# A change to a kernel

A Trainium2 kernel in raw Bass. Each change is traced through the code before it is run; then its result is given, and at the end why.

## The inputs

The reference program's inputs, by name, type and shape:

~~~text
L0_attn_x: float32 [1, 1024, 512]
L0_attn_Wq: float32 [4096, 512]
L0_attn_Wk: float32 [1024, 512]
L0_attn_Wv: float32 [1024, 512]
L0_attn_Wo: float32 [512, 4096]
L0_attn_q_norm_w: float32 [128]
L0_attn_k_norm_w: float32 [128]
L0_ffn_gate_w: int32 [512, 1792]
L0_ffn_gate_z: int32 [4, 1792]
L0_ffn_gate_s: float32 [4, 1792]
L0_ffn_up_w: int32 [512, 1792]
L0_ffn_up_z: int32 [4, 1792]
L0_ffn_up_s: float32 [4, 1792]
L0_ffn_down_w: int32 [1792, 512]
L0_ffn_down_z: int32 [14, 512]
L0_ffn_down_s: float32 [14, 512]
~~~

## The kernel

This version passes the check below. Parts that the changes do not touch are left out, as marked.

~~~python
from contextlib import ExitStack
import numpy as np
import concourse.bass as bass
from concourse import mybir
F32 = mybir.dt.float32
F32R = mybir.dt.float32r
I32 = mybir.dt.int32
ALU = mybir.AluOpType
ACT = mybir.ActivationFunctionType
P = 128
TOK, DM = 1024, 512
HEADS, GROUPS, HD = 32, 8, 128
PER = HEADS // GROUPS
HID = 1792
QT = TOK // P
KT = DM // P
IT = HID // P
CH = 512
NC = TOK // CH
CT = CH // P
LN_EPS, RMS_EPS = 1e-5, 1e-6
MASKED = -1e30
ROW = 512
TILES = list(range(QT - 1, -1, -1))
# ... lines 25 to 31 left out
PT_COLS = 2048 + 1664 + 4 * STEP + STEP
# ... lines 33 to 38 left out
def parts(t):
    return [(0, 4), (4, t - 3)] if t >= CT else [(0, t + 1)]
LOTS = [(t, n) for t in TILES for n in range(len(parts(t)))]
PARTS = ["ss0"] + LOTS[:LOTS.index((3, 0))] + ["ss1"] + LOTS[LOTS.index((3, 0)):]
LN_PARTS = QT + 1
assert len(PARTS) % 2 == 0
def place_in_head(h, key):
    i = PARTS.index(key)
    return i - 1 if isinstance(h, int) and h == HEADS - 1 and i > PARTS.index("ss1") else i
def part_no(h, key):
    return LN_PARTS + len(PARTS) * h + place_in_head(h, key)
def hi_no(h, key):
# ... lines 51 to 57 stand in the diff
        nx = (j + 1) % PER
# ... lines 59 to 65 stand in the diff
EPI = ["w1", "w3", "v0_0", "w5", "w7", "w0", "w2", "w4", "w6"]
def split_by_act(name):
    return name[0] in "vq"
class Places:
    def __init__(self, kind, g=None):
        self.order = {"pro": PRO, "first": FIRST, "steady": STEADY, "last": LAST, "epi": EPI}[kind]
        hi = lambda names: sum(map(split_by_act, names))
        a, b = len(PRO), hi(PRO)
        if kind == "pro":
            self.a, self.b, self.parity = 0, 0, 0
            return
        if kind == "first":
            self.a, self.b, self.parity = a, b, a % 2
            return
        a, b = a + len(FIRST), b + hi(FIRST)
        self.parity = a % 2
        if kind == "epi":
            self.a, self.b = a + len(STEADY) * (GROUPS - 2) + len(LAST), b + hi(STEADY) * (GROUPS - 2) + hi(LAST)
            self.parity = self.a % 2
            return
        n, m = len(STEADY), hi(STEADY)
        self.a, self.b = g * n + (a - n), g * m + (b - m)
    def n(self, name, more=1):
        return self.a + (self.order.index(name) + more)
    def hi(self, name):
        i = self.order.index(name)
        return self.b + sum(map(split_by_act, self.order[:i + 1]))
    def bank(self, name):
        return (self.parity + self.order.index(name)) % 2
assert len(STEADY) % 2 == 0
def f(ap):
    return ap.bitcast(F32)
# ... lines 98 to 101 left out
def attention(nc, stack, keep, x, wq, wkv, wo, slopes, qkw, mats, down_sc):
    sb = lambda n, shape, dt=F32: stack.enter_context(nc.sbuf_tensor(n, shape, dt))
    sem = lambda n: stack.enter_context(nc.semaphore(n))
    xh, xl, s_acc = keep["xh"], keep["xl"], keep["s"]
    xs = s_acc[:, :].rearrange("p (i n) -> p i n", i=QT)
    sT = s_acc[:, :].rearrange("p (m n) -> p m n", m=KT)
    pt_h, pt_l = sb("pt_h", [P, PT_COLS], F32R), sb("pt_l", [P, PT_COLS], F32R)
    oT_h, oT_l = sb("oT_h", [P, PER, TOK], F32R), sb("oT_l", [P, PER, TOK], F32R)
    kT_h, kT_l = sb("kT_h", [P, TOK], F32R), sb("kT_l", [P, TOK], F32R)
# ... lines 111 to 113 left out
    wkv_h, wkv_l = (keep[n][:, :].rearrange("p (k w) -> p k w", w=2 * HD) for n in ("w0_h", "w0_l"))
    wo_h, wo_l = sb("wo_h", [P, PER, DM], F32R), sb("wo_l", [P, PER, DM], F32R)
    wq_in, wo_in = sb("wq_in", [P, KT, HD]), sb("wo_in", [P, DM])
    kv = keep["stage"][:, 0:QT * 2 * HD].rearrange("p (k w) -> p k w", w=2 * HD)
    wkv_in = keep["stage"][:, QT * 2 * HD:].rearrange("p (k w) -> p k w", w=2 * HD)
# ... lines 119 to 122 left out
    ident = sb("ident", [P, P])
    sl = sb("sl", [P, HEADS])
    qk_w = sb("qk_w", [P, 2])
    qk = sb("qk", [P, 1])
    cst = sb("cst", [P, 3])
    stats = sb("stats", [P, QT, 6])
    mv = sb("mv", [P, QT, 2])
    var_e = sb("var_e", [P, QT])
    rstd = sb("rstd", [P, QT])
    kss, kms, kinv = sb("kss", [P, QT]), sb("kms", [P, QT]), sb("kinv", [P, QT])
    ssum = sb("ssum", [P, QT])
    ms, root, inv, ninv, coef = (sb(n, [P, QT]) for n in ("ms", "root", "inv", "ninv", "coef"))
    low, rsum, rinv = sb("low", [P, QT]), sb("rsum", [P, QT]), sb("rinv", [P, QT])
    S = [stack.enter_context(nc.psum_tensor(f"S{n}", [P, 2 * CH], F32)) for n in range(2)]
    T = [stack.enter_context(nc.psum_tensor(f"T{n}", [P, CH], F32)) for n in range(2)]
    O = [stack.enter_context(nc.psum_tensor(f"O{n}", [P, CH], F32)) for n in range(2)]
    LN_BANKS = [T[0][:, :], T[1][:, :]] + [S[n // 2][:, n % 2 * CH:(n % 2 + 1) * CH] for n in range(4)]
    x_in = [sem(f"x_in{i}") for i in range(QT)]
    tab_in = sem("tab_in")
    wq_ld, wkv_ld, wo_ld = sem("wq_ld"), sem("wkv_ld"), sem("wo_ld")
# ... lines 143 to 149 stand in the diff
        sem("kss_ready"), sem("kms_ready"), sem("kinv_ready"), sem("kn_ready"), sem("v_ready"))
    kt_ready, kt_hi, kt_lo = sem("kt_ready"), sem("kt_hi"), sem("kt_lo")
    ms_ready = sem("ms_ready")
    root_ready, coef_ready = sem("root_ready"), sem("coef_ready")
    bias_ready, scores_ready, logits_ready = sem("bias_ready"), sem("scores_ready"), sem("logits_ready")
    exps_ready, rinv_ready, probs_ready = sem("exps_ready"), sem("rinv_ready"), sem("probs_ready")
    wq_hi, wkv_hi, wo_hi, v_hi_done = sem("wq_hi"), sem("wkv_hi"), sem("wo_hi"), sem("v_hi_done")
    SETUP = 6
    ffn_in, ffn_f = staging(keep["stage"])
    slot = {"gate": slice(0, CH), "up": slice(CH, 2 * CH)}
    ffn_ld, ffn_diff, ffn_scaled, ffn_hi, ffn_ready = (
        {k: keep[f"{k}_{n}"] for k in ffn_in} for n in ("ld", "diff", "scaled", "w_hi", "w_ready"))
# ... lines 162 to 164 left out
    def pt_lot(pt, t, n):
        k0, m = parts(t)[n]
        c, ql = t // CT, t % CT
        if k0 == 0 and c == 1:
            return pt[:, 0:4 * CH].rearrange("p (k w) -> p k w", w=CH)[:, :, ql * P:(ql + 1) * P]
        a = DIAG[c] + ql * P
        return pt[:, a:a + m * STEP].rearrange("p (k w) -> p k w", w=STEP)[:, :, 0:P]
    block = stack.enter_context(nc.Block())
    @block.sync
# ... lines 174 to 181 stand in the diff
        sp.dma_start(wo_in[:, :], wo[0]).then_inc(wo_ld, 16)
        sp.dma_start(keep["dsc"][:, :, :], down_sc).then_inc(keep["dsc_in"], 16)
        def group(g, last=False):
            for j in range(PER):
# ... lines 186 to 195 stand in the diff
                    sp.dma_start(wq_in[:, :, :], wq[h + 1]).then_inc(wq_ld, 16)
                    sp.wait_ge(wo_split, h + 1)
                    sp.dma_start(wo_in[:, :], wo[h + 1]).then_inc(wo_ld, 16)
        def ffn_load(i):
            for k, (w_i, z_i, s_i) in ffn_in.items():
                w, z, s = (m[i] for m in mats[k])
                sp.dma_start(w_i, w).then_inc(ffn_ld[k], 16)
                sp.dma_start(z_i, z.to_broadcast([P, CH])).then_inc(ffn_ld[k], 16)
                sp.dma_start(s_i, s.to_broadcast([P, CH])).then_inc(ffn_ld[k], 16)
        group(0)
        for g in range(1, GROUPS - 1):
            group(g)
        group(GROUPS - 1, last=True)
        for k in ffn_in:
            sp.wait_ge(ffn_ready[k], 1)
        ffn_load(1)
    @block.gpsimd
    def _(pool):
        g_ = nc.gpsimd
        g_.memset(cst[:, 0:1], -0.5).then_inc(setup, 1)
        g_.memset(cst[:, 1:2], 0.5).then_inc(setup, 1)
        g_.memset(cst[:, 2:3], -1.0).then_inc(setup, 1)
        g_.memset(ident[:, :], 0.0).then_inc(setup, 1)
# ... lines 219 to 221 left out
        g_.affine_select(out=ident[:, :], in_=ident[:, :], compare_op=ALU.not_equal, fill=1.0, base=0,
                         pattern=[[-1, P]], channel_multiplier=1).then_inc(setup, 1)
        g_.affine_select(out=rel[:, :], in_=rel[:, :], compare_op=ALU.is_ge, fill=MASKED, base=TOK - P,
                         pattern=[[-1, TOK]], channel_multiplier=1).then_inc(setup, 1)
        for c in range(NC):
            a, _, _ = pt_range(c, CT * c + 3)
            for pt in (pt_h, pt_l):
                g_.memset(f(pt[:, a:a + P]), 0.0).then_inc(setup, 1)
        def lo_part(lo, src, hi, hi_done, done, n):
            pool.wait_ge(hi_done, n + 1)
            g_.tensor_tensor(lo, src, f(hi), ALU.subtract).then_inc(done, 1)
# ... lines 233 to 239 stand in the diff
            cs = slice(c * CT, (c + 1) * CT)
# ... lines 241 to 250 stand in the diff
        def bias(h, idx):
            t = TILES[idx]
            c = t // CT
            pool.wait_ge(coef_ready, h * 4 + (2 - c) * 2)
            if idx < 4:
                if not (isinstance(h, int) and h == 0):
                    prev = TILES[idx + 4]
                    pool.wait_ge(tr_ready, part_no(h - 1, last_lot(prev)) + 1)
            else:
                prev = TILES[idx - 4]
                pool.wait_ge(tr_ready, part_no(h, last_lot(prev)) + 1)
# ... lines 262 to 288 stand in the diff
            at = Places(kind, g)
            last = kind == "last"
            for j in range(PER):
                h = g * PER + j
# ... lines 293 to 299 stand in the diff
                    wq_lo(h + 1)
                norms(h, 0)
                if j == 0:
# ... lines 303 to 308 stand in the diff
                        pool.wait_ge(ffn_diff[k], 1)
                        g_.tensor_tensor(ffn_f[k], ffn_f[k], ffn_in[k][2], ALU.mult).then_inc(ffn_scaled[k], 1)
                if last and j == 3:
                    for k in ffn_in:
                        pool.wait_ge(ffn_hi[k], 1)
                        g_.tensor_tensor(keep["w0_l"][:, slot[k]], ffn_f[k], f(keep["w0_h"][:, slot[k]]),
# ... lines 315 to 321 stand in the diff
                    bias(h + 1, 1)
        group(0, "first")
        for g in range(1, GROUPS - 1):
            group(g, "steady")
        group(GROUPS - 1, "last")
    @block.scalar
    def _(act):
        a_ = nc.scalar
        def lot(h, t, n):
            m = parts(t)[n][1]
            act.wait_ge(tr_ready, part_no(h, (t, n)) + 1)
            bank = T[place_in_head(h, (t, n)) % 2]
            a_.activation(pt_lot(pt_h, t, n), bank[:, 0:m * P].rearrange("p (k w) -> p k w", w=P),
                          ACT.Copy).then_inc(tr_hi, 1)
# ... lines 336 to 343 left out
        def q_hi(at, name):
# ... lines 345 to 347 left out
            a_.activation(sq[:, cs], O[at.bank(name)][:, :], ACT.Square).then_inc(out_hi, 1)
        def v_hi(at, name, j):
            cs = slice(CH * (name[1] == "1"), CH * (name[1] == "1") + CH)
            act.wait_ge(out_ready, at.n(name))
            a_.activation(oT_h[:, j, cs], O[at.bank(name)][:, :], ACT.Copy).then_inc(out_hi, 1)
        def k_squares(at, names, g):
            for name in names:
                act.wait_ge(out_free, at.n(name))
                for k in (2 * int(name[2]), 2 * int(name[2]) + 1):
                    if not (isinstance(g, int) and g * QT + k == 0):
                        act.wait_ge(kss_ready, g * QT + k)
                    a_.activation(junk[:, :], kv[:, k, 0:HD], ACT.Square,
                                  accum_out=kss[:, k:k + 1]).then_inc(kss_ready, 1)
        def wq_hi_part(h):
            act.wait_ge(wq_ld, h * 16 + 16)
            a_.activation(wq_h[:, :, :], wq_in[:, :, :], ACT.Copy).then_inc(wq_hi, 1)
# ... lines 364 to 386 stand in the diff
                prev = not (kind == "first" and j == 0)
                if prev:
                    lots(h - 1, 1)
# ... lines 390 to 398 stand in the diff
                if prev:
                    v_hi(at, f"v0_{j}", (j - 1) % PER)
                lots(h, 7)
                wo_hi_part(h, j)
                if more:
                    wq_hi_part(h + 1)
                exp(h, 2)
                lots(h, 6)
                if j == 0:
                    a_.activation(v_h[:, :, :], kv[:, :, HD:2 * HD], ACT.Copy).then_inc(v_hi_done, 1)
# ... lines 409 to 424 left out
                if kind == "last" and j == 2:
                    for k in ffn_in:
                        act.wait_ge(ffn_scaled[k], 1)
                        a_.activation(keep["w0_h"][:, slot[k]], ffn_f[k], ACT.Copy).then_inc(ffn_hi[k], 1)
        group(0, "first")
        for g in range(1, GROUPS - 1):
            group(g, "steady")
        group(GROUPS - 1, "last")
        lots(HEADS - 1, 1)
        lots(HEADS - 1, 0)
        v_hi(Places("epi"), "v0_0", PER - 1)
    @block.vector
    def _(dve):
        v_ = nc.vector
        def ln_stats(tiles):
# ... lines 440 to 475 stand in the diff
            bank = T[place_in_head(h, (t, n)) % 2]
            v_.tensor_tensor(pt_lot(pt_l, t, n), bank[:, 0:m * P].rearrange("p (k w) -> p k w", w=P),
                             f(pt_lot(pt_h, t, n)), ALU.subtract).then_inc(tr_lo, 1)
        def lots(h, t):
            for n in range(len(parts(t))):
                lot(h, t, n)
        def logits(h, idx):
            t = TILES[idx]
            n = h * QT + (idx + 1)
            dve.compute_val(n)
            dve.wait_ge(setup, SETUP + 5)
            dve.wait_ge(bias_ready, n)
            dve.wait_ge(scores_ready, n)
            v_.tensor_tensor_reduce(out=pbuf(idx, t), in0=S[idx % 2][:, BASE[t]:BASE[t] + (t + 1) * P],
                                    in1=pbuf(idx, t), scale=ninv[:, t:t + 1], scalar=3e38, op0=ALU.add,
                                    op1=ALU.min, accum_out=low[:, idx:idx + 1]).then_inc(logits_ready, 1)
        def normalise(h, idx):
            dve.wait_ge(exps_ready, h * QT + (idx + 1))
            v_.reciprocal(rinv[:, idx:idx + 1], rsum[:, idx:idx + 1]).then_inc(rinv_ready, 1)
# ... lines 495 to 498 left out
        def q_lo(at, name):
            cs = slice(CH * (name[2] == "1"), CH * (name[2] == "1") + CH)
            dve.wait_ge(out_hi, at.hi(name))
            v_.tensor_tensor(q_l[:, cs], O[at.bank(name)][:, :], f(q_h[:, cs]), ALU.subtract).then_inc(out_free, 1)
        def v_lo(at, name, j):
            cs = slice(CH * (name[1] == "1"), CH * (name[1] == "1") + CH)
            dve.wait_ge(out_hi, at.hi(name))
            v_.tensor_tensor(oT_l[:, j, cs], O[at.bank(name)][:, :], f(oT_h[:, j, cs]),
                             ALU.subtract).then_inc(out_free, 1)
        def mean_sq(h, c, part, bank):
            cs = slice(c * CT, (c + 1) * CT)
            n = h * 2 + (2 - c)
            dve.wait_ge(tr_ready, part + 1)
            v_.tensor_reduce(out=ssum[:, cs], in_=bank[:, :].rearrange("p (k w) -> p k w", w=P),
                             axis=mybir.AxisListType.X, op=ALU.add).then_inc(tr_lo, 1)
            dve.wait_ge(tr_lo, part + 1)
            v_.tensor_scalar(ms[:, cs], ssum[:, cs], HD * RMS_EPS, None, ALU.add).then_inc(ms_ready, 1)
        def kv_copy(at, names, g):
            for name in names:
                k = 2 * int(name[2])
                dve.wait_ge(v_ready, g)
# ... lines 520 to 554 stand in the diff
                more = not (last and j == PER - 1)
                prev = not (kind == "first" and j == 0)
                w = not (kind == "first" and j < 2)
                unit = 4 * (j % 2)
                if prev and j > 0:
                    normalise(h - 1, 7)
                if j > 0:
                    logits(h, 0)
                if prev:
                    lots(h - 1, 1)
                    lots(h - 1, 0)
                if j > 0:
# ... lines 567 to 572 stand in the diff
                    logits(h, 1)
                if j == 0:
                    normalise(h, 0)
                mean_sq(h, 0, part_no(h, "ss0"), T[0])
                normalise(h, 1)
                if prev:
                    v_lo(at, f"v0_{j}", (j - 1) % PER)
                lot(h, 7, 0)
# ... lines 581 to 621 stand in the diff
                        dve.wait_ge(ffn_ld[k], 48)
                        v_.tensor_tensor(ffn_f[k], w_i, z_i, ALU.subtract).then_inc(ffn_diff[k], 1)
        group(0, "first")
        for g in range(1, GROUPS - 1):
            group(g, "steady")
        group(GROUPS - 1, "last")
        epi = Places("epi")
        normalise(HEADS - 1, 7)
        project(epi, "w1", 1)
        lots(HEADS - 1, 1)
        project(epi, "w3", 3)
        lots(HEADS - 1, 0)
        v_lo(epi, "v0_0", PER - 1)
# ... lines 635 to 637 left out
    def _(pe):
        mm = nc.tensor.matmul
        def products(out, terms, between=None, done=0):
            n = 0
            for ah, al, bh, bl in terms:
                for a, b in ((ah, bh), (ah, bl), (al, bh)):
                    ins = mm(out, a, b, start=(n == 0), stop=(n == 3 * len(terms) - 1))
# ... lines 645 to 653 left out
        def lot(h, t, n):
# ... lines 655 to 659 left out
            bank = T[place_in_head(h, (t, n)) % 2]
            for k in range(m):
                ins = nc.tensor.transpose(bank[:, k * P:(k + 1) * P],
# ... lines 663 to 667 left out
        def scores(h, idx):
            t = TILES[idx]
            if not (isinstance(h, int) and h == 0 and idx < 2):
                pe.wait_ge(logits_ready, h * QT + (idx - 1))
            bank = S[idx % 2]
            qs = slice(t * P, (t + 1) * P)
            cuts = CUTS[t]
            for q, last in ((q_h, False), (q_l, True)):
                for k0, w in cuts:
                    out = bank[:, BASE[t] + k0:BASE[t] + k0 + w]
                    if not last:
                        mm(out, q[:, qs], kT_h[:, k0:k0 + w], start=True, stop=False)
                        mm(out, q[:, qs], kT_l[:, k0:k0 + w], start=False, stop=False)
                    else:
                        ins = mm(out, q[:, qs], kT_h[:, k0:k0 + w], start=False, stop=True)
            ins.then_inc(scores_ready, 1)
        def values(at, name, h, wait, between=None):
# ... lines 685 to 691 left out
            for kt in range(n):
                a, w, q0 = pt_range(c, kt)
                o = out[:, q0:q0 + w]
                for i, (v, pt) in enumerate(((v_h, pt_h), (v_h, pt_l), (v_l, pt_h))):
                    ins = mm(o, v[:, kt, :], pt[:, a:a + w], start=(kt + i == 0), stop=(kt == n - 1 and i == 2))
                    for work in (between or {}).get(3 * kt + i + 1, ()):
                        work()
            ins.then_inc(out_ready, 1)
        def q_proj(at, name, h, between=None):
            c = int(name[2])
            out = take(at, name)
            pe.wait_ge(wq_split, h + 1)
            cs = slice(c * CH, (c + 1) * CH)
            products(out[:, :], [(wq_h[:, k, :], wq_l[:, k, :], xh[:, k, cs], xl[:, k, cs]) for k in range(KT)],
                     between).then_inc(out_ready, 1)
        def squares(hi, c, part, bank):
            pe.wait_ge(out_hi, hi)
            pe.wait_ge(tr_lo, part - 1)
            for k in range(CT):
                a = (c * CT + k) * P
                ins = nc.tensor.transpose(bank[:, k * P:(k + 1) * P], sq[:, a:a + P], ident[:, :])
# ... lines 713 to 732 stand in the diff
            pe.wait_ge(wo_split, h0 + 2)
            pe.wait_ge(out_free, outputs)
# ... lines 735 to 764 stand in the diff
                more = not (last and j == PER - 1)
                prev = not (kind == "first" and j == 0)
                def w_unit(n, h=h, j=j):
                    if kind == "first" and j < 2:
                        return
                    project(at, f"w{n}_{j}", 4 * (j % 2) + n, h - 2 - j % 2, 0 if j >= 2 else 2,
                            at.n(f"v0_{j - j % 2}"))
                if j > 0:
                    scores(h, 0)
                if prev:
                    lots(h - 1, 1)
                if j > 0:
# ... lines 777 to 785 stand in the diff
                if prev:
                    values(at, f"v0_{j}", h - 1, None, {9: [squares0]})
                else:
                    squares0()
                lots(h, 7)
                scores(h, 2)
# ... lines 792 to 795 left out
                scores(h, 3)
                lot(h, 5, 0)
                if more:
                    q_proj(at, f"qc1_{nx}", h + 1, {6: [lambda h=h: lot(h, 5, 1)]})
# ... lines 800 to 802 left out
                scores(h, 4)
                lot(h, 4, 0)
                if more:
                    w_unit(2)
                lot(h, 4, 1)
# ... lines 808 to 814 stand in the diff
                scores(h, 6)
                lots(h, 3)
                values(at, f"v1_{j}", h, g + 1 if j == 0 else None, {12: [lambda h=h: lots(h, 2)]})
                w_unit(3)
                scores(h, 7)
        group(0, "first")
        for g in range(1, GROUPS - 1):
            group(g, "steady")
        group(GROUPS - 1, "last")
        epi = Places("epi")
        v1_split = Places("last", GROUPS - 1).n(f"v1_{PER - 1}")
        def last_unit(name):
            unit = int(name[1])
# ... lines 828 to 835 left out
def ffn(nc, stack, keep, xT, mats, outT):
    sb = lambda n, shape, dt=F32: stack.enter_context(nc.sbuf_tensor(n, shape, dt))
    sem = lambda n: stack.enter_context(nc.semaphore(n))
    xh, xl = keep["xh"], keep["xl"]
# ... lines 840 to 862 left out
    POOL_UNITS = 6
# ... lines 864 to 876 left out
    def _(sp):
        def load(k, i, first=False):
# ... lines 879 to 898 left out
    def _(pool):
        g_ = nc.gpsimd
        def scale(k, i):
# ... lines 902 to 911 left out
        def step(i, b, first=False, last=False):
# ... lines 913 to 926 left out
        step(0, 0, first=True)
# ... lines 928 to 939 left out
    def _(act):
        a_ = nc.scalar
        def weights(k, i, b, wait=None):
# ... lines 943 to 952 left out
        def step(i, b, first=False, last=False):
# ... lines 954 to 977 left out
        step(0, 0, first=True)
# ... lines 979 to 987 left out
    def _(dve):
        v_ = nc.vector
        def hidden(i, c, first=False):
# ... lines 991 to 995 left out
        def add(i, units):
            for u in units:
                m, c = UNIT[u]
                dst = yT[:, m, c * CH:(c + 1) * CH]
# ... lines 1000 to 1013 left out
        def step(i, first=False, last=False):
# ... lines 1015 to 1027 left out
        step(0, first=True)
# ... lines 1029 to 1035 left out
        def times_s(n):
# ... lines 1037 to 1039 left out
            dst = yT[:, m, cs] if n < POOL_UNITS else silu_ps(n)
            v_.tensor_tensor(dst, silu_ps(n), sT[:, m, cs], ALU.mult).then_inc(prod_ready, 1)
        def last_add(n):
            i, u = LAST[n]
            m, c = UNIT[u]
            dst = yT[:, m, c * CH:(c + 1) * CH]
# ... lines 1046 to 1067 left out
    def _(pe):
        mm = nc.tensor.matmul
        def gate_up(i, c, b, first=False, kinds=KIND[:2]):
            cs = slice(c * CH, (c + 1) * CH)
            for k, ps, ready, free in (("gate", gate_ps, gate_ready, sg_ready), ("up", up_ps, up_ready, hid_ready)):
# ... lines 1073 to 1078 left out
                for kt in range(KT):
                    ws = slice(kt * P, (kt + 1) * P)
                    for a, x_ in ((w_h, xh), (w_h, xl), (w_l, xh)):
                        ins = mm(ps[c][:, :], a[k][b][:, ws], x_[:, kt, cs], start=(n == 0), stop=(n == 3 * KT - 1))
                        n += 1
                ins.then_inc(ready, 1)
        def y_units(i, b, units, first=False, place=None):
# ... lines 1086 to 1098 left out
        gate_up(0, 0, 0, first=True)
        gate_up(0, 1, 0, first=True)
        gate_up(1, 0, 1)
        y_units(0, 0, range(0, 4), first=True)
# ... lines 1103 to 1123 left out
def program(nc, x, xT, wq, wkv, wo, slopes, qkw, gate, up, down, down_sc, outT):
    with ExitStack() as keep_stack:
        keep_stack.enter_context(nc.sbuf_tensor("front", [P, 224], F32))
        keep = {
            "xh": keep_stack.enter_context(nc.sbuf_tensor("xh", [P, KT, TOK], F32R)),
            "xl": keep_stack.enter_context(nc.sbuf_tensor("xl", [P, KT, TOK], F32R)),
            "s": keep_stack.enter_context(nc.sbuf_tensor("s_acc", [P, KT * TOK], F32)),
        }
        keep["stage"] = keep_stack.enter_context(nc.sbuf_tensor("stage", [P, 6 * CH], F32))
        for n in ("w0_h", "w0_l"):
            keep[n] = keep_stack.enter_context(nc.sbuf_tensor(n, [P, 2 * CH], F32R))
        keep["dsc"] = keep_stack.enter_context(nc.sbuf_tensor("dsc", [P, IT, KT], F32))
        keep_stack.enter_context(nc.sbuf_tensor("pad", [P, ROW - IT * KT], F32))
        keep["dsc_in"] = keep_stack.enter_context(nc.semaphore("dsc_in"))
        for k in ("gate", "up", "down"):
            for n in ("ld", "diff", "scaled", "w_hi", "w_ready"):
                keep[f"{k}_{n}"] = keep_stack.enter_context(nc.semaphore(f"{k}_{n}"))
# ... lines 1141 to 1182 left out
~~~

## The check

Each version is built for the chip and then run in the instruction-level simulator with its race detector on. The run must end, and the outputs must be finite and agree with the reference within bounds. A version can fail by a data race, a semaphore race, a deadlock, NaN or inf, wrong values, a read of memory that it has not written, or a refusal by the build. The simulator fills memory that was never written with NaN and refuses most reads of bytes that still belong to an earlier tile.

## Change 1, to the kernel above

~~~diff
--- before.py
+++ after.py
@@ -51,7 +51,7 @@
     return QT + len(LOTS) * h + LOTS.index(key)
 def last_lot(t):
     return t, len(parts(t)) - 1
-PRO = ["kv0", "kv1", "kv2", "kv3", "qc1_0"]
+PRO = ["kv0", "kv1", "kv2", "qc1_0", "kv3"]
 def group_order(first, last):
     out = []
     for j in range(PER):
@@ -59,7 +59,10 @@
         more = not (last and j == PER - 1)
         prev, w = not (first and j == 0), not (first and j < 2)
         out += [f"qc0_{j}"] + [f"v0_{j}"] * prev + [f"w0_{j}", f"w1_{j}"] * w
-        out += [f"qc1_{nx}"] * more + [f"w2_{j}"] * w + [f"kv{j}"] * (not last)
+        if first and j == 0:
+            out += ["kv0", "qc1_1"]
+        else:
+            out += [f"qc1_{nx}"] * more + [f"w2_{j}"] * w + [f"kv{j}"] * (not last)
         out += [f"v1_{j}"] + [f"w3_{j}"] * w
     return out
 FIRST, STEADY, LAST = group_order(True, False), group_order(False, False), group_order(False, True)
@@ -143,7 +146,7 @@
     wq_split, wkv_split, wo_split = sem("wq_split"), sem("wkv_split"), sem("wo_split")
     setup, ln_st, ln_mv, ln_var, ln_rstd, xn_ready = (
         sem("setup"), sem("ln_st"), sem("ln_mv"), sem("ln_var"), sem("ln_rstd"), sem("xn_ready"))
-    sT_zero, qk_ready = sem("sT_zero"), sem("qk_ready")
+    warm, qk_ready = sem("warm"), sem("qk_ready")
     tr_ready, tr_hi, tr_lo = sem("tr_ready"), sem("tr_hi"), sem("tr_lo")
     out_ready, out_hi, out_free = sem("out_ready"), sem("out_hi"), sem("out_free")
     kss_ready, kms_ready, kinv_ready, kn_ready, v_ready = (
@@ -174,8 +177,6 @@
     def _(sp):
         for i in range(QT):
             sp.dma_start(xs[:, i, :], x[i]).then_inc(x_in[i], 16)
-            if i == CT - 1:
-                sp.dma_start(wkv_in[:, :, :], wkv[0]).then_inc(wkv_ld, 16)
         sp.dma_start(wq_in[:, :, :], wq[0]).then_inc(wq_ld, 16)
         sp.dma_start(sl[:, :], slopes).then_inc(tab_in, 16)
         sp.dma_start(qk_w[:, :], qkw).then_inc(tab_in, 16)
@@ -186,10 +187,10 @@
                 h = g * PER + j
                 if last and j == 1:
                     sp.wait_ge(v_ready, GROUPS)
-                    sp.wait_ge(wkv_split, GROUPS)
+                    sp.wait_ge(wkv_split, GROUPS + 1)
                     ffn_load(0)
                 if j == 0 and not last:
-                    sp.wait_ge(wkv_split, g + 1)
+                    sp.wait_ge(wkv_split, g + 2)
                     sp.dma_start(wkv_in[:, :, :], wkv[g + 1]).then_inc(wkv_ld, 16)
                 if not (last and j == PER - 1):
                     sp.wait_ge(wq_split, h + 1)
@@ -233,7 +234,10 @@
         def wq_lo(h):
             lo_part(wq_l[:, :, :], wq_in[:, :, :], wq_h[:, :, :], wq_hi, wq_split, h)
         def wkv_lo(g):
-            lo_part(wkv_l[:, :, :], wkv_in[:, :, :], wkv_h[:, :, :], wkv_hi, wkv_split, g)
+            lo_part(wkv_l[:, :, :], wkv_in[:, :, :], wkv_h[:, :, :], wkv_hi, wkv_split, g + 1)
+        def wkv_lo_half(n):
+            ks = slice(2 * n, 2 * n + 2)
+            lo_part(wkv_l[:, ks, :], wkv_in[:, ks, :], wkv_h[:, ks, :], wkv_hi, wkv_split, n)
         def wo_lo(h, j):
             lo_part(wo_l[:, j, :], wo_in[:, :], wo_h[:, j, :], wo_hi, wo_split, h)
         def norms(h, c):
@@ -241,10 +245,11 @@
             n = h * 2 + (1 - c)
             pool.wait_ge(ms_ready, n + 1)
             half = lambda k: cst[:, k:k + 1].to_broadcast([P, CT])
-            g_.tensor_tensor(root[:, cs], ms[:, cs], half(1), ALU.pow).then_inc(root_ready, 1)
             g_.tensor_tensor(inv[:, cs], ms[:, cs], half(0), ALU.pow).then_inc(root_ready, 1)
+            pool.wait_ge(root_ready, n * 2 + 1)
+            g_.tensor_tensor(root[:, cs], ms[:, cs], inv[:, cs], ALU.mult).then_inc(root_ready, 1)
+            g_.tensor_tensor(ninv[:, cs], inv[:, cs], half(2), ALU.mult).then_inc(coef_ready, 1)
             pool.wait_ge(root_ready, n * 2 + 2)
-            g_.tensor_tensor(ninv[:, cs], inv[:, cs], half(2), ALU.mult).then_inc(coef_ready, 1)
             slope = sl[:, bass.ds(h, 1)] if not isinstance(h, int) else sl[:, h:h + 1]
             g_.tensor_tensor(coef[:, cs], root[:, cs], slope.to_broadcast([P, CT]),
                              ALU.mult).then_inc(coef_ready, 1)
@@ -262,27 +267,36 @@
             w = (t + 1) * P
             g_.tensor_tensor(pbuf(idx, t), rel[:, TOK - w:TOK], coef[:, t:t + 1].to_broadcast([P, w]),
                              ALU.mult).then_inc(bias_ready, 1)
-        def k_norm(g):
-            pool.wait_ge(kms_ready, g + 1)
-            g_.tensor_tensor(kinv[:, :], kms[:, :], cst[:, 0:1].to_broadcast([P, QT]),
+        def k_norm(g, c):
+            n = NC * g + c
+            cs = slice(c * CT, (c + 1) * CT)
+            pool.wait_ge(kms_ready, n + 1)
+            g_.tensor_tensor(kinv[:, cs], kms[:, cs], cst[:, 0:1].to_broadcast([P, CT]),
                              ALU.pow).then_inc(kinv_ready, 1)
-            pool.wait_ge(kinv_ready, g + 1)
-            g_.tensor_tensor(kv[:, :, 0:HD], kv[:, :, 0:HD],
-                             kinv[:, :].rearrange("p (k o) -> p k o", o=1).to_broadcast([P, QT, HD]),
+            pool.wait_ge(kinv_ready, n + 1)
+            g_.tensor_tensor(kv[:, cs, 0:HD], kv[:, cs, 0:HD],
+                             kinv[:, cs].rearrange("p (k o) -> p k o", o=1).to_broadcast([P, CT, HD]),
                              ALU.mult).then_inc(kn_ready, 1)
+        def ln_rows(n):
+            ts = slice(2 * n, 2 * n + 2)
+            pool.wait_ge(ln_var, n + 1)
+            g_.tensor_tensor(rstd[:, ts], var_e[:, ts], cst[:, 0:1].to_broadcast([P, 2]), ALU.pow).then_inc(ln_rstd, 1)
+            pool.wait_ge(ln_rstd, n + 1)
+            for i in (2 * n, 2 * n + 1):
+                g_.tensor_scalar(xs[:, i, :], xs[:, i, :], mv[:, i, 0:1], rstd[:, i:i + 1], ALU.subtract,
+                                 ALU.mult).then_inc(xn_ready, 1)
         pool.wait_ge(setup, SETUP + 5)
-        for c in range(NC):
-            cs = slice(c * CT, (c + 1) * CT)
-            pool.wait_ge(ln_var, c + 1)
-            g_.tensor_tensor(rstd[:, cs], var_e[:, cs], cst[:, 0:1].to_broadcast([P, CT]), ALU.pow).then_inc(ln_rstd, 1)
-            if c == 0:
-                wkv_lo(0)
+        wkv_lo_half(0)
+        ln_rows(0)
+        wkv_lo_half(1)
+        ln_rows(1)
+        ln_rows(2)
+        ln_rows(3)
         wq_lo(0)
-        pool.wait_ge(tr_ready, QT)
-        g_.memset(s_acc[:, :], 0.0).then_inc(sT_zero, 1)
+        k_norm(0, 0)
         pool.wait_ge(tab_in, 32)
-        k_norm(0)
         norms(0, 1)
+        k_norm(0, 1)
         bias(0, 0)
         bias(0, 1)
         def group(g, kind):
@@ -293,7 +307,7 @@
                 more = not (last and j == PER - 1)
                 bias(h, 2)
                 bias(h, 3)
-                if j == 0 and not last:
+                if j == 0 and not last and kind != "first":
                     wkv_lo(g + 1)
                 wo_lo(h, j)
                 if more:
@@ -303,6 +317,8 @@
                     lo_part(v_l[:, :, :], kv[:, :, HD:2 * HD], v_h[:, :, :], v_hi_done, v_ready, g)
                 bias(h, 4)
                 bias(h, 5)
+                if j == 2 and not last:
+                    k_norm(g + 1, 0)
                 bias(h, 6)
                 if last and j == 2:
                     for k in ffn_in:
@@ -315,7 +331,7 @@
                                          ALU.subtract).then_inc(ffn_ready[k], 1)
                 bias(h, 7)
                 if j == PER - 1 and not last:
-                    k_norm(g + 1)
+                    k_norm(g + 1, 1)
                 if more:
                     norms(h + 1, 1)
                     bias(h + 1, 0)
@@ -364,23 +380,40 @@
         def wkv_hi_part(g):
             act.wait_ge(wkv_ld, g * 16 + 16)
             a_.activation(wkv_h[:, :, :], wkv_in[:, :, :], ACT.Copy).then_inc(wkv_hi, 1)
+        def kT_hi_part(g, cs):
+            a_.activation(kT_h[:, cs], S[0][:, cs], ACT.Copy, scale=qk[:, 0:1]).then_inc(kt_hi, 1)
         def wo_hi_part(h, j):
             act.wait_ge(wo_ld, h * 16 + 16)
             a_.activation(wo_h[:, j, :], wo_in[:, :], ACT.Copy).then_inc(wo_hi, 1)
-        wkv_hi_part(0)
+        act.dma_start(wkv_in[:, :, :], wkv[0]).then_inc(wkv_ld, 16)
+        act.wait_ge(wkv_ld, 16)
+        for n in range(2):
+            ks = slice(2 * n, 2 * n + 2)
+            a_.activation(wkv_h[:, ks, :], wkv_in[:, ks, :], ACT.Copy).then_inc(wkv_hi, 1)
         wq_hi_part(0)
-        for i in range(QT):
-            act.wait_ge(tr_ready, i + 1)
-            a_.activation(xh[:, :, i * P:(i + 1) * P], LN_BANKS[i % 6].rearrange("p (k w) -> p k w", w=P),
-                          ACT.Copy).then_inc(tr_hi, 1)
         pro = Places("pro")
-        k_squares(pro, ["kv0", "kv1", "kv2", "kv3"], 0)
+        def ln_hi(tiles):
+            for i in tiles:
+                act.wait_ge(tr_ready, i + 1)
+                a_.activation(xh[:, :, i * P:(i + 1) * P], LN_BANKS[i % 6].rearrange("p (k w) -> p k w", w=P),
+                              ACT.Copy).then_inc(tr_hi, 1)
+        ln_hi(range(0, 5))
+        k_squares(pro, ["kv0"], 0)
+        ln_hi(range(5, 7))
+        k_squares(pro, ["kv1"], 0)
+        ln_hi(range(7, 8))
+        k_squares(pro, ["kv2"], 0)
         q_hi(pro, "qc1_0")
+        act.wait_ge(qk_ready, 1)
+        act.wait_ge(kt_ready, 1)
+        kT_hi_part(0, slice(0, CH))
+        k_squares(pro, ["kv3"], 0)
+        wkv_hi_part(1)
         def group(g, kind):
             at = Places(kind, g)
-            act.wait_ge(qk_ready, 1)
-            act.wait_ge(kt_ready, g + 1)
-            a_.activation(kT_h[:, :], S[0][:, :], ACT.Copy, scale=qk[:, 0:1]).then_inc(kt_hi, 1)
+            if kind != "first":
+                act.wait_ge(kt_ready, g + 2)
+                kT_hi_part(g, slice(0, TOK))
             for j in range(PER):
                 h = g * PER + j
                 more = not (kind == "last" and j == PER - 1)
@@ -390,9 +423,12 @@
                     lots(h - 1, 0)
                 if j > 0:
                     exp(h, 0)
-                elif kind != "last":
+                elif kind == "steady":
                     wkv_hi_part(g + 1)
                 q_hi(at, f"qc0_{j}")
+                if kind == "first" and j == 0:
+                    act.wait_ge(kt_ready, 2)
+                    kT_hi_part(0, slice(CH, TOK))
                 if j == 0:
                     exp(h, 0)
                 exp(h, 1)
@@ -440,36 +476,32 @@
             for i in tiles:
                 dve.wait_ge(x_in[i], 16)
                 v_.bn_stats(stats[:, i, :], xs[:, i, :]).then_inc(ln_st, 1)
-        def ln_variance(c):
-            tiles = range(c * CT, (c + 1) * CT)
-            for i in tiles:
+        def ln_variance(n):
+            for i in (2 * n, 2 * n + 1):
                 dve.wait_ge(ln_st, i + 1)
                 v_.bn_aggr(mv[:, i, :], stats[:, i, :]).then_inc(ln_mv, 1)
-            dve.wait_ge(ln_mv, (c + 1) * CT)
-            cs = slice(c * CT, (c + 1) * CT)
-            v_.tensor_scalar(var_e[:, cs], mv[:, cs, 1], LN_EPS, None, ALU.add).then_inc(ln_var, 1)
-        def ln_normalise(tiles):
-            for i in tiles:
-                dve.wait_ge(ln_rstd, i // CT + 1)
-                v_.tensor_scalar(xs[:, i, :], xs[:, i, :], mv[:, i, 0:1], rstd[:, i:i + 1], ALU.subtract,
-                                 ALU.mult).then_inc(xn_ready, 1)
+            dve.wait_ge(ln_mv, 2 * n + 2)
+            ts = slice(2 * n, 2 * n + 2)
+            v_.tensor_scalar(var_e[:, ts], mv[:, ts, 1], LN_EPS, None, ALU.add).then_inc(ln_var, 1)
         def ln_lo(tiles):
             for i in tiles:
                 dve.wait_ge(tr_hi, i + 1)
                 cs = slice(i * P, (i + 1) * P)
                 v_.tensor_tensor(xl[:, :, cs], LN_BANKS[i % 6].rearrange("p (k w) -> p k w", w=P),
                                  f(xh[:, :, cs]), ALU.subtract).then_inc(tr_lo, 1)
-        ln_stats(range(0, 4))
+        v_.memset(f(pt_h[:, 0:P + CH]), 0.0).then_inc(warm, 1)
+        ln_stats(range(0, 2))
         ln_variance(0)
+        ln_stats(range(2, 4))
+        ln_variance(1)
         ln_stats(range(4, 6))
-        ln_normalise(range(0, 4))
-        ln_stats(range(6, 8))
-        ln_variance(1)
         ln_lo(range(0, 2))
-        ln_normalise(range(4, 6))
-        ln_lo(range(2, 4))
-        ln_normalise(range(6, 8))
-        ln_lo(range(4, 6))
+        ln_variance(2)
+        ln_stats(range(6, 7))
+        ln_lo(range(2, 3))
+        ln_stats(range(7, 8))
+        ln_variance(3)
+        ln_lo(range(3, 4))
         def lot(h, t, n):
             m = parts(t)[n][1]
             dve.wait_ge(tr_hi, hi_no(h, (t, n)) + 1)
@@ -520,35 +552,49 @@
                 dve.wait_ge(out_ready, at.n(name))
                 v_.tensor_copy(kv[:, k:k + 2, :], O[at.bank(name)][:, :].rearrange("p (k w) -> p k w", w=2 * HD)
                                ).then_inc(out_free, 1)
-        def k_mean_sq(g):
-            dve.wait_ge(kss_ready, g * QT + QT)
-            v_.tensor_scalar(kms[:, :], kss[:, :], 1.0 / HD, RMS_EPS, ALU.mult, ALU.add).then_inc(kms_ready, 1)
-        def project(at, name, unit):
+        def k_mean_sq(g, c):
+            cs = slice(c * CT, (c + 1) * CT)
+            dve.wait_ge(kss_ready, g * QT + (c + 1) * CT)
+            v_.tensor_scalar(kms[:, cs], kss[:, cs], 1.0 / HD, RMS_EPS, ALU.mult, ALU.add).then_inc(kms_ready, 1)
+        def kT_lo_part(cs):
+            v_.scalar_tensor_tensor(out=kT_l[:, cs], in0=S[0][:, cs], scalar=qk[:, 0:1], in1=f(kT_h[:, cs]),
+                                    op0=ALU.mult, op1=ALU.subtract).then_inc(kt_lo, 1)
+        def project(at, name, unit, begin=False):
             m, c = divmod(unit, NC)
             dst = sT[:, m, c * CH:(c + 1) * CH]
             dve.wait_ge(out_ready, at.n(name))
-            v_.tensor_tensor(dst, O[at.bank(name)][:, :], dst, ALU.add).then_inc(out_free, 1)
+            if begin:
+                v_.tensor_copy(dst, O[at.bank(name)][:, :]).then_inc(out_free, 1)
+            else:
+                v_.tensor_tensor(dst, O[at.bank(name)][:, :], dst, ALU.add).then_inc(out_free, 1)
         pro = Places("pro")
-        for n in range(4):
-            if n == 1:
-                ln_lo(range(6, 8))
-                dve.wait_ge(tab_in, 32)
-                v_.tensor_tensor(qk[:, :], qk_w[:, 0:1], qk_w[:, 1:2], ALU.mult).then_inc(qk_ready, 1)
+        def first_kv_copy(n):
             dve.wait_ge(out_ready, pro.n(f"kv{n}"))
             v_.tensor_copy(kv[:, 2 * n:2 * n + 2, :], O[pro.bank(f"kv{n}")][:, :].rearrange("p (k w) -> p k w", w=2 * HD)
                            ).then_inc(out_free, 1)
-        k_mean_sq(0)
+        first_kv_copy(0)
+        ln_lo(range(4, 6))
+        first_kv_copy(1)
+        ln_lo(range(6, 8))
+        dve.wait_ge(tab_in, 32)
+        v_.tensor_tensor(qk[:, :], qk_w[:, 0:1], qk_w[:, 1:2], ALU.mult).then_inc(qk_ready, 1)
+        k_mean_sq(0, 0)
+        first_kv_copy(2)
         q_lo(pro, "qc1_0")
+        dve.wait_ge(kt_hi, 1)
+        kT_lo_part(slice(0, CH))
         mean_sq(0, 1, QT, T[1])
-        dve.wait_ge(sT_zero, 1)
+        first_kv_copy(3)
+        k_mean_sq(0, 1)
+        dve.wait_ge(wkv_hi, 3)
+        v_.tensor_tensor(wkv_l[:, :, :], wkv_in[:, :, :], f(wkv_h[:, :, :]), ALU.subtract).then_inc(wkv_split, 1)
         def group(g, kind):
             at = Places(kind, g)
             last = kind == "last"
             if kind != "first":
                 normalise(g * PER - 1, 7)
-            dve.wait_ge(kt_hi, g + 1)
-            v_.scalar_tensor_tensor(out=kT_l[:, :], in0=S[0][:, :], scalar=qk[:, 0:1], in1=f(kT_h[:, :]),
-                                    op0=ALU.mult, op1=ALU.subtract).then_inc(kt_lo, 1)
+                dve.wait_ge(kt_hi, g + 2)
+                kT_lo_part(slice(0, TOK))
             for j in range(PER):
                 h = g * PER + j
                 nx = (j + 1) % PER
@@ -567,6 +613,12 @@
                     normalise(h, 0)
                     logits(h, 1)
                     q_lo(at, f"qc0_{j}")
+                elif kind == "first":
+                    q_lo(at, f"qc0_{j}")
+                    dve.wait_ge(kt_hi, 2)
+                    kT_lo_part(slice(CH, TOK))
+                    logits(h, 0)
+                    logits(h, 1)
                 else:
                     logits(h, 0)
                     q_lo(at, f"qc0_{j}")
@@ -581,41 +633,45 @@
                 logits(h, 2)
                 lot(h, 7, 1)
                 if w:
-                    project(at, f"w0_{j}", unit)
+                    project(at, f"w0_{j}", unit, kind == "first")
                 normalise(h, 2)
+                if j == 2 and not last:
+                    k_mean_sq(g + 1, 0)
                 lot(h, 6, 0)
                 if w:
-                    project(at, f"w1_{j}", unit + 1)
+                    project(at, f"w1_{j}", unit + 1, kind == "first")
                 lot(h, 6, 1)
                 logits(h, 3)
                 lot(h, 5, 0)
                 normalise(h, 3)
                 lot(h, 5, 1)
                 logits(h, 4)
+                if kind == "first" and j == 0:
+                    kv_copy(at, ["kv0"], 1)
                 if more:
                     q_lo(at, f"qc1_{nx}")
                 else:
-                    project(at, f"w2_{j}", unit + 2)
+                    project(at, f"w2_{j}", unit + 2, kind == "first")
                 lot(h, 4, 0)
                 normalise(h, 4)
                 if w and more:
-                    project(at, f"w2_{j}", unit + 2)
+                    project(at, f"w2_{j}", unit + 2, kind == "first")
                 lot(h, 4, 1)
                 logits(h, 5)
                 normalise(h, 5)
-                if not last:
+                if not last and (prev or j > 0):
                     kv_copy(at, [f"kv{j}"], g + 1)
                 if more:
                     mean_sq(h + 1, 1, part_no(h, "ss1"), T[place_in_head(h, "ss1") % 2])
                 logits(h, 6)
                 if j == PER - 1 and not last:
-                    k_mean_sq(g + 1)
+                    k_mean_sq(g + 1, 1)
                 lots(h, 3)
                 normalise(h, 6)
                 lots(h, 2)
                 v_lo(at, f"v1_{j}", j)
                 if w:
-                    project(at, f"w3_{j}", unit + 3)
+                    project(at, f"w3_{j}", unit + 3, kind == "first")
                 logits(h, 7)
                 if last and j == 1:
                     for k, (w_i, z_i, _) in ffn_in.items():
@@ -713,20 +769,22 @@
             ins.then_inc(tr_ready, 1)
         def kv_proj(at, name, g, between=None):
             out = take(at, name)
-            pe.wait_ge(wkv_split, g + 1)
+            pe.wait_ge(wkv_split, g + 2)
             for i in range(2):
+                if at.order is PRO:
+                    pe.wait_ge(tr_lo, 2 * int(name[2]) + i + 1)
                 a = (2 * int(name[2]) + i) * P
                 ins = products(out[:, i * 2 * HD:(i + 1) * 2 * HD],
                                [(xh[:, k, a:a + P], xl[:, k, a:a + P], wkv_h[:, k, :], wkv_l[:, k, :])
                                 for k in range(KT)], between, i * 3 * KT)
             ins.then_inc(out_ready, 1)
-        def k_transposes(g):
-            pe.wait_ge(kn_ready, g + 1)
-            if not (isinstance(g, int) and g == 0):
-                pe.wait_ge(logits_ready, g * (PER * QT) - 1)
-            for k in range(QT):
+        def k_transposes(tiles):
+            for k in tiles:
                 ins = nc.tensor.transpose(S[0][:, k * P:(k + 1) * P], kv[:, k, 0:HD], ident[:, :])
             ins.then_inc(kt_ready, 1)
+        def first_k_transposes(c):
+            pe.wait_ge(kn_ready, c + 1)
+            k_transposes(range(c * CT, (c + 1) * CT))
         def project(at, name, unit, h0, j0, outputs):
             m, c = divmod(unit, NC)
             out = take(at, name)
@@ -735,30 +793,44 @@
             ms_, cs = slice(m * P, (m + 1) * P), slice(c * CH, (c + 1) * CH)
             products(out[:, :], [(wo_h[:, j, ms_], wo_l[:, j, ms_], oT_h[:, j, cs], oT_l[:, j, cs])
                                  for j in (j0, j0 + 1)]).then_inc(out_ready, 1)
+        pro = Places("pro")
+        def idle_matmuls(n):
+            for _ in range(n):
+                mm(O[1][:, :], pt_h[:, 0:P], pt_h[:, P:P + CH], start=True, stop=True)
+        def ln_transposes(i):
+            pe.wait_ge(xn_ready, i + 1)
+            if i >= 6:
+                pe.wait_ge(tr_lo, i - 5)
+            for k in range(KT):
+                ins = nc.tensor.transpose(LN_BANKS[i % 6][:, k * P:(k + 1) * P],
+                                          xs[:, i, k * P:(k + 1) * P], ident[:, :])
+            ins.then_inc(tr_ready, 1)
+        pe.wait_ge(warm, 1)
+        idle_matmuls(14)
         pe.wait_ge(setup, SETUP + 5)
-        pro = Places("pro")
-        def ln_transposes(tiles):
-            for i in tiles:
-                pe.wait_ge(xn_ready, i + 1)
-                if i >= 6:
-                    pe.wait_ge(tr_lo, i - 5)
-                for k in range(KT):
-                    ins = nc.tensor.transpose(LN_BANKS[i % 6][:, k * P:(k + 1) * P],
-                                              xs[:, i, k * P:(k + 1) * P], ident[:, :])
-                ins.then_inc(tr_ready, 1)
-        ln_transposes(range(0, 6))
-        for n in range(4):
-            pe.wait_ge(tr_lo, 2 * n + 2)
-            kv_proj(pro, f"kv{n}", 0)
-            if n == 0:
-                ln_transposes(range(6, 8))
+        ln_transposes(0)
+        idle_matmuls(1)
+        ln_transposes(1)
+        idle_matmuls(3)
+        for n in range(3):
+            kv_proj(pro, f"kv{n}", 0, {6: [lambda n=n: ln_transposes(2 * n + 2)], 18: [lambda n=n: ln_transposes(2 * n + 3)]})
+        pe.wait_ge(tr_lo, QT)
         q_proj(pro, "qc1_0", 0)
+        kv_proj(pro, "kv3", 0, {4: [lambda: first_k_transposes(0)],
+                                14: [lambda: squares(pro.hi("qc1_0"), 1, QT, T[1])]})
         def group(g, kind):
             at = Places(kind, g)
             last = kind == "last"
             if kind == "first":
-                q_proj(at, "qc0_0", 0, {9: [lambda: squares(pro.hi("qc1_0"), 1, QT, T[1])]})
-            k_transposes(g)
+                q_proj(at, "qc0_0", 0)
+                def first_scores():
+                    pe.wait_ge(kt_lo, 2)
+                    scores(0, 0)
+                kv_proj(at, "kv0", 1, {6: [lambda: first_k_transposes(1)], 20: [first_scores]})
+            else:
+                pe.wait_ge(kn_ready, NC * (g + 1))
+                pe.wait_ge(logits_ready, g * (PER * QT) - 1)
+                k_transposes(range(QT))
             for j in range(PER):
                 h = g * PER + j
                 nx = (j + 1) % PER
@@ -777,9 +849,10 @@
                     q_proj(at, f"qc0_{j}", h, {6: [lambda h=h: lots(h - 1, 0), lambda h=h: scores(h, 1)]})
                 elif prev:
                     q_proj(at, f"qc0_{j}", h, {6: [lambda h=h: lots(h - 1, 0)]})
+                if j == 0 and prev:
+                    pe.wait_ge(kt_lo, g + 2)
+                    scores(h, 0)
                 if j == 0:
-                    pe.wait_ge(kt_lo, g + 1)
-                    scores(h, 0)
                     scores(h, 1)
                 def squares0(h=h, j=j):
                     squares(at.hi(f"qc0_{j}"), 0, part_no(h, "ss0"), T[0])
@@ -808,7 +881,7 @@
                 scores(h, 5)
                 def squares1(h=h, nx=nx):
                     squares(at.hi(f"qc1_{nx}"), 1, part_no(h, "ss1"), T[place_in_head(h, "ss1") % 2])
-                if not last:
+                if not last and (prev or j > 0):
                     kv_proj(at, f"kv{j}", g + 1, {3 * KT: [squares1]})
                 elif more:
                     squares1()
~~~

### Trace

1. Hunks in order.
 - PRO becomes kv0, kv1, kv2, qc1_0, kv3; the first group's order becomes qc0_0, kv0, qc1_1, v1_0 (`out_*` counts, O banks).
 - `sT_zero` becomes `warm`.
 - SP drops the wkv[0] load; its `wkv_split` waits rise by one.
 - Pool: wkv halves; norms reordered (inv, root = ms*inv, ninv); `k_norm` split by c; new `ln_rows`; s_acc memset gone; k_norm(g+1, 0) at j == 2.
 - ACT: issues the wkv[0] DMA, interleaves `ln_hi` with `k_squares`, and splits kT_hi in the first group.
 - DVE: LN order, warm memset of pt_h[:, 0:640], split `k_mean_sq`, `begin` projections, wkv_l of group 1, early kv0 copy.
 - PE: idle matmuls into O[1], interleaved transposes, first-group scores inside kv0.

2. Output banks and counts. PRO gives kv0 O0, kv1 O1, kv2 O0, qc1_0 O1, kv3 O0. FIRST has a = 5, parity 1: qc0_0 O1, kv0 O0, qc1_1 O1, v1_0 O0. PE issues qc0_0, then kv0 before the j loop; at j = 0 `if not last and (prev or j > 0)` skips kv and falls to `elif more: squares1()`. DVE frees in the order kv0, kv1, kv2, qc1_0, kv3, qc0_0, kv0, qc1_1, v1_0. The lists agree, and lengths are unchanged, so later parities hold.

3. Warm-up. `v_.memset(f(pt_h[:, 0:P + CH]), 0.0).then_inc(warm, 1)` writes 640 columns; PE waits `warm` 1 and reads exactly 0:128 and 128:640. O[1] receives 512 columns, one bank. PE is its only user until kv1, whose `start` overwrites it. Does Pool's zeroing of pt_h touch the same columns? `pt_range` and DIAG are left out; `pt_lot` puts the c = 1 off-diagonal part in 0:2048 and PT_COLS adds separate room for the rest, so the visible layout keeps them apart. ACT's first pt_h write waits `tr_ready`, incremented after these matmuls; the Trainium skill's TensorE page says matmuls complete in program order.

4. LN on DVE and Pool. `ln_variance(n)` waits `ln_st` up to 2n+2 and `ln_mv` 2n+2, then increments `ln_var` to n+1. `ln_rows(n)` waits that, then its own `ln_rstd` n+1, so mv and rstd are landed before `tensor_scalar` reads them. The xs rows come from DMA through x_in, bn_stats and the same chain. The operands are SBUF with [P, 1] scalars, so Pool touches no PSUM.

5. Is there a cycle in the prologue?
 - Tiles 0 and 1 are transposed, then kv0 waits `tr_lo` 1 and 2; DVE reaches ln_lo(0:2) after ln_variance(1). Inside kv0, tiles 2 and 3 are transposed.
 - kv1 waits `tr_lo` 3 and 4. DVE gives 3 after variance 2 and stats 6, and 4 after variance 3, none needing kv1. Tiles 4 and 5 follow inside kv1.
 - ACT finishes ln_hi 0..4 (tile 4 from kv1 count 6), then k_squares kv0 needs `out_free` 1; DVE supplies it after ln_lo(3).
 - kv2 waits `out_free` 1, `tr_lo` 5 and 6; tile 5's `tr_hi` follows k_squares kv0. Tile 6 at count 6 needs `tr_lo` 1, tile 7 needs 2.
 - ACT's k_squares kv1 needs `out_free` 2, given before DVE's ln_lo(6:8), which in turn needs ACT tile 7 after k_squares kv1. The order is consistent.

6. kv3 and the first K half. PE waits `tr_lo` 8, runs qc1_0, then kv3. At count 4, first_k_transposes(0) needs `kn_ready` 1: kss_ready 4 (kv0, kv1), k_mean_sq(0, 0), k_norm(0, 0). It writes S[0] 0:512, whose LN tile 2 is read. At count 14 squares needs `out_hi` 1 and fills T[1], free after `tr_lo` 8. DVE does q_lo, waits kt_hi 1, then mean_sq (tr_ready 9), then frees kv3 as `out_free` 5. ACT waits kt_ready 1 before k_squares kv3; that wait does not depend on kv3's end. PE reaches both insertions without needing kv3 freed.

7. Second K half. k_norm(0, 1) follows norms(0, 1) and needs kms_ready 2, hence kss_ready 8 after kv3's squares. PE runs qc0_0, then kv0: count 6 transposes into S[0] 512:1024, another bank than that of the first K half. Count 20 waits kt_lo 2, which needs ACT q_hi(qc0_0), kT_hi (kt_hi 2), and DVE q_lo then kT_lo. No side waits for kv0's result, so no cycle. scores(0, 0) overwrites S[0] only after kt_lo 2; scores(0, 1) comes after the product. Steady: kt waits of g+2 match 2 + g increments, and `kn_ready` NC*(g+1) is 4 at g = 1, matching four k_norm calls.

8. wkv semaphores, with two incrementing engines. Pool gives 1 and 2. SP waits 2, loads wkv[1]; ACT waits wkv_ld 32 and raises wkv_hi to 3; DVE waits 3 and raises `wkv_split` to 3. So DVE's increment is ordered after Pool's. At g = 1, SP waits 3, loads wkv[2], ACT raises wkv_hi to 4, Pool's wkv_lo(2) waits n+1 = 4 and raises split to 4; kv_proj(2) waits 4. Last: 9 = GROUPS + 1. ACT overwrites wkv_h only after `out_free` 5, so PE's kv3 has finished reading it; DVE overwrites wkv_l after out_ready for kv3.

9. Early copy of group 1's kv0 over V of group 0. `dve.wait_ge(v_ready, g)` with g = 1 guards it. Could DVE block there? Pool increments v_ready before bias(0, 4), and DVE's preceding logits(0, 4) waits bias 5, so the wait is already met. K tiles 0 and 1 were consumed before kt_hi 2. The next free, qc1_1, follows as PE expects. ACT's k_squares for it stands in left-out lines; its wait is `out_free` 7, which this copy gives.

10. s_acc without the memset. First-group projections run at j = 2 (units 0..3) and j = 3 (units 4..7), each with `kind == "first"` for w0, w1, w2, w3. All eight units are copied once before any add. Every xs read ended with the LN transposes, whose results DVE has consumed, so the alias is ordered.

11. norms. inv raises root_ready to 2n+1, root to 2n+2; each reader waits. ninv is the first coef_ready increment and coef the second, as bias's even counts require. root = ms * ms^-0.5 is the same value.

12. Mid-group k_norm(g+1, 0). DVE's k_mean_sq(g+1, 0) at j == 2 needs squares of kv0 and kv1, projected at j = 0 and 1. Pool then scales kv 0:4 while DVE's kv2 copy writes 4:6: disjoint. Pool's later bias 6 waits behind it, but k_mean_sq precedes logits 6 on DVE, so no loop closes. The exact ACT position is left out.

13. Weighing. No fault was found. The riskiest new access is scores(0, 0) into S[0] during kv0; `pe.wait_ge(kt_lo, 2)` closes it. What remains is the left-out layout of pt and the ACT tail of each head. The forecast is a pass.

Verdict before the run: it passes the check (chance of passing: 85 in 100).

### Result

The version passed the check. It also gave the right result on a Trainium2 chip.

## Why change 1 passed

A near version failed with a data race:

~~~text
PsumBankConflict: PSUM bank conflict (core 0): DVE READ(O0) and the earlier PE WRITE(O0) both use PSUM bank 6, partitions 0-31, and nothing orders them: the earlier instruction is PE instruction #296 and engine DVE is only synchronized with PE instructions through #278.
Prior Instruction I-7817 :  PE Matmult out=[dt.float32@O0_set:[[512, 128], [1, 512]]] in=[dt.float32r@pt_h_set+1024:[[5632, 128], [1, 512]], dt.float32r@v_h_set+256:[[1024, 128], [1, 128]]] start_tensor_calc=False stop_tensor_calc=False tile_size=(128, 128) tile_position=(0, 0) 
[cut]
~~~

From that version to this one:

~~~diff
--- before.py
+++ after.py
@@ -647,4 +647,6 @@
                 lot(h, 5, 1)
                 logits(h, 4)
+                if kind == "first" and j == 0:
+                    kv_copy(at, ["kv0"], 1)
                 if more:
                     q_lo(at, f"qc1_{nx}")
@@ -658,5 +660,5 @@
                 logits(h, 5)
                 normalise(h, 5)
-                if not last:
+                if not last and (prev or j > 0):
                     kv_copy(at, [f"kv{j}"], g + 1)
                 if more:
~~~

The rule comes from the code and the message: `out_free` is one running count, so each count means the intended output only if DVE frees outputs in the order in which PE makes them.

PE makes the first outputs as kv0, kv1, kv2, qc1_0, kv3, qc0_0, kv0, qc1_1, v1_0. Group 1's kv0 is the seventh, in O0; qc1_1 is the eighth, in O1; v1_0 is the ninth, in O0 again. The passing version calls `kv_copy(at, ["kv0"], 1)` before ``q_lo(at, f"qc1_{nx}")``, so count 7 means that O0 was read.

The near version called it after that `q_lo`. The `q_lo` of qc1_1 then raised `out_free` to 7 with kv0 still in O0. `take` is left out, but alternating banks imply that v1_0 waits for 7, and the message fits. It shows DVE reading O0 after a PE write there whose operands are `pt_h` and `v_h`, which is a `values` product, likely v1_0 at kt 2. Nothing orders the two, and O0 is bank 6 after S (0 to 3) and T (4, 5).

The skill's PSUM page says that such an overlap on a chip raises an error and can return wrong data. The near version on a chip: not run. The passing version gave the right result there.

The trace in hindsight. The forecast was right. Step 2 decided it: it listed PE's order and DVE's order of frees and found that "The lists agree", the exact property that the near version lacked. Step 9 placed the moved copy before qc1_1's free and gave its count, 7, correctly. Step 13 ranked scores(0, 0) as the riskiest access, while the near run broke on the O0 free order. The waits inside `take`, used in steps 2 and 5, and the ACT position of kv0's squares, used in steps 9 and 12, are in left-out lines. The pass settles for the simulator the doubts about the pt layout and the ACT tail.

To carry over. When a change reorders outputs that share alternating PSUM banks and one running free count, list the producer's order and the freeing engine's order side by side. One swapped pair lets a later output's free stand for a bank that is still being read.
